# A change to a kernel

A Trainium2 kernel in raw Bass. Each change is traced through the code before it is run; then its result is given, and at the end why.

## The inputs

The reference program's inputs, by name, type and shape:

~~~text
x: float32 [64, 128, 512]
adj: float32 [128, 128]
L0_gnn_bias: float32 [128]
L1_gnn_bias: float32 [512]
L2_gnn_bias: float32 [512]
L3_gnn_W_lang: float32 [512, 512]
L3_gnn_W_grav: float32 [512, 512]
L3_gnn_W_V: float32 [512, 512]
L3_gnn_W_O: float32 [512, 512]
L3_gnn_gate_logit: float32 []
L3_gnn_log_sigma: float32 []
~~~

## The kernel

This version passes the check below. Parts that the changes do not touch are left out, as marked.

~~~python
import concourse.bass as bass
from concourse import mybir
from contextlib import ExitStack
F32 = mybir.dt.float32
F16 = mybir.dt.float16
ALU = mybir.AluOpType
ACT = mybir.ActivationFunctionType
AX = mybir.AxisListType
def gnn_kernel(nc, x, adj, bias0, bias1, bias2, w_lang, w_grav, w_v, w_o, gate_logit, log_sigma, out):
    NB, L, N = x.shape
    P = 128
    assert L == P
    T = N // P
    G = 4
    NG = NB // G
# ... lines 16 to 21 left out
    XN_SCALE = 2.0 ** 8
    ADJ_SCALE = 2.0 ** 10
    W1_SCALE = 2.0 ** 8
    XW_SCALE = 2.0 ** 6
# ... lines 26 to 30 left out
    with ctx:
        ctx.enter_context(nc.allow_non_contiguous_dma(reason="biases of one element per partition"))
        def sb(name, shape, dt):
            return ctx.enter_context(nc.sbuf_tensor(name, shape, dt))
        def sem(name):
            return ctx.enter_context(nc.semaphore(name))
        bank = [ctx.enter_context(nc.psum_tensor(f"bank{i}", [P, N], F32)) for i in range(8)]
        ident = sb("ident", [P, P], F32)
        ones = sb("ones", [P, P], F32)
# ... lines 40 to 42 left out
        adj_off = sb("adj_off", [P, P], F32)
        adj_s = sb("adj_s", [P, P], F32)
        adj_hi = sb("adj_hi", [P, P], F16)
        adj_lo = sb("adj_lo", [P, P], F16)
# ... lines 47 to 63 left out
        x_hi = sb("x_hi", [P, G, N], F16)
        x_lo = sb("x_lo", [P, G, N], F16)
        xw_hi = sb("xw_hi", [P, 2, N], F16)
        xw_lo = sb("xw_lo", [P, 2, N], F16)
        t_sb = sb("t_sb", [P, G, N], F32)
        y_f = sb("y_f", [P, G, N], F32)
        y_hi = sb("y_hi", [P, G, N], F16)
        y_lo = sb("y_lo", [P, G, N], F16)
        h_two = [sb("h_sb0", [P, G, N], F32), sb("h_sb1", [P, G, N], F32)]
# ... lines 73 to 83 left out
        expo = sb("expo", [P, N], F32)
        a_g = sb("a_g", [P, N], F32)
# ... lines 86 to 88 left out
        k_g = sb("k_g", [P, N], F32)
# ... lines 90 to 98 left out
        rstd = sb("rstd", [P, 5, G], F32)
        nmr = sb("nmr", [P, 4, G], F32)
# ... lines 101 to 105 left out
        coef = sb("coef", [P, 2, G], F32)
        xa = [x_in, xb]
        sqr = t_sb
        xn_f = y_f
        xn_hi, xn_lo = y_hi, y_lo
        ss = sb("ss", [P, G * T], F32)
        ssm = sb("ssm", [P, G * T], F32)
        rs = sb("rs", [P, 5, G * T], F32)
        s_sb = h_two[0]
        work = t3
        a_sb = o_sb
        w_stage = [y_f, t_sb, xb, x_in]
        wot = yt_hi[:, :, :, :].rearrange("p a t n -> p (a t n)").bitcast(F32).rearrange(
            "p (t n) -> p t n", t=T)
        prod_f = yt_lo[:, :, :, :].rearrange("p a t n -> p (a t n)").bitcast(F32).rearrange(
            "p (t n) -> p t n", t=T)
        an_f = prod_f
        top8 = sb("top8", [P, T, 8], F32)
        held = sb("held", [P, 2], F32)
        dcol = sb("dcol", [P, 8, T], F32)
        const_set = sem("const_set")
        small_in = sem("small_in")
        xa_in = [sem("xa_in0"), sem("xa_in1")]
        squared = sem("squared")
        x_turned = sem("x_turned")
        ss_done = sem("ss_done")
        rs_link = sem("rs_link")
        rs_sqrt = sem("rs_sqrt")
        rb_done = sem("rb_done")
        xn_done = sem("xn_done")
        xnhi_done = sem("xnhi_done")
        xnlo_done = sem("xnlo_done")
        sim_done = sem("sim_done")
        w_in = sem("w_in")
        s_copied = sem("s_copied")
        s_turned = sem("s_turned")
        s_mirrored = sem("s_mirrored")
# ... lines 143 to 165 left out
        xwhi_done = sem("xwhi_done")
        xwlo_done = sem("xwlo_done")
# ... lines 168 to 170 left out
        dve_link = sem("dve_link")
# ... lines 172 to 174 left out
        norm_ready = sem("norm_ready")
        yhi_done = sem("yhi_done")
        yf_done = sem("yf_done")
        ylo_done = sem("ylo_done")
        h_done = sem("h_done")
# ... lines 180 to 186 left out
        gram_done = sem("gram_done")
        sq_ready = sem("sq_ready")
        pe_bc = sem("pe_bc")
        dist_done = sem("dist_done")
        exp_done = sem("exp_done")
        ag_done = sem("ag_done")
        cg_ready = sem("cg_ready")
        cl_ready = sem("cl_ready")
        kg_done = sem("kg_done")
        k_done = sem("k_done")
        t3_done = sem("t3_done")
        st3_done = sem("st3_done")
        o_done = sem("o_done")
        out_sent = sem("out_sent")
        pool_link = sem("pool_link")
        RS_LINKS, DG_LINKS = 6, 9
# ... lines 203 to 209 stand in the diff
        GRAM_BANK = bank[6]
        BC_BANK = bank[7]
        MIX_N, WIDE_N, TR_N = 3 * G, 2 * T + 2 * G, T + 1
        mix_of = lambda layer, g, b: MIX_N * g + G * layer + b
        GRAV, LANG = 0, 1
        yt_of = lambda which, g, j: WIDE_N * g + T * which + j
        u_of = lambda g, b: WIDE_N * g + 2 * T + b
        ku_of = lambda g, b: WIDE_N * g + 2 * T + G + b
        def stages_before(i):
            if isinstance(i, int):
                return min(i, NG), max(i - 1, 0), max(i - 2, 0)
            return i, i - 1, i - 2
        def r_of(i, what):
            order = ["ln0", "ln3", "ln1", "lang", "ln2"]
            if isinstance(i, int):
                fronts, backs, tails = stages_before(i)
                here = {"ln0": i < NG, "ln1": i < NG, "ln2": i < NG, "lang": 1 <= i <= NG, "ln3": i >= 2}
                return 3 * fronts + backs + tails + [w for w in order if here[w]].index(what)
            return 5 * i - 3 + order.index(what)
        LINKS = (3 * 5, 17, 6)
        def links_before(i):
            if isinstance(i, int):
# ... lines 232 to 234 left out
        def bcast_mid(ap, n):
            return ap.rearrange("p (a m) -> p a m", a=1).to_broadcast([P, n, ap.shape[1]])
        def bcast_last(ap, m):
            return ap.rearrange("p (n a) -> p n a", a=1).to_broadcast([P, ap.shape[1], m])
        def tiles(ap):
            return ap.rearrange("p (t m) -> p t m", t=T)
        block = ctx.enter_context(nc.Block())
        @block.sync
        def _(eng):
# ... lines 244 to 254 left out
            with eng.Fori(1, NG // 2) as pair:
                for u in range(2):
                    eng.wait_ge(xn_done, (2 * pair + u - 1) * G)
                    eng.wait_ge(x_turned, (2 * pair + u - 1) * G)
                    load_xa(2 * pair + u, u)
# ... lines 260 to 281 left out
            with eng.Fori(2, NG - 1) as i:
                next_x(i + 1)
                store(i - 2)
            for g in range(NG - 3, NG):
                store(g)
            eng.wait_ge(out_sent, 16 * NG)
        @block.tensor
        def _(eng):
            def product3(dst, a_hi, a_lo, b_hi, b_lo, start, stop):
                eng.matmul(dst, a_hi, b_hi, start=start, stop=False)
                eng.matmul(dst, a_hi, b_lo, start=False, stop=False)
                return eng.matmul(dst, a_lo, b_hi, start=False, stop=stop)
            def turn_x(q, u, b, loads=0, first=False):
# ... lines 295 to 298 left out
                for t in range(T):
                    c = slice(t * P, (t + 1) * P)
                    last = eng.transpose(XT_BANK[b % 2][:, c], xa[u][:, b, c], ident[:, :])
                last.then_inc(x_turned, 1)
            def spread_norms(q, u, b, first=False):
# ... lines 304 to 307 left out
                for t in range(T):
                    c = b * T + t
                    last = eng.transpose(RB_BANK[b % 2][:, t * P:(t + 1) * P],
                                         rs[:, 3 + u, c:c + 1].to_broadcast([P, P]), ident[:, :])
                last.then_inc(rb_done, 1)
            def similarity(q, b, first=False, end=False):
                eng.wait_ge(xnlo_done, q * G + b + 1)
                eng.wait_ge(xnhi_done, q * G + b + 1)
                for t in range(T):
                    c = slice(t * P, (t + 1) * P)
                    r = slice(t * P, N)
                    last = product3(S_BANK[t][:, t * P:N], xn_hi[:, b, c], xn_lo[:, b, c],
                                    xn_hi[:, b, r], xn_lo[:, b, r], start=first, stop=end)
                last.then_inc(sim_done, 1)
# ... lines 322 to 339 left out
            with eng.Fori(0, NG // 2 - 1) as pair:
                sim_group(2 * pair + 1, 1, loads=pair + 2)
                sim_group(2 * pair + 2, 0, loads=pair + 2)
            sim_group(NG - 1, 1, end=True)
            for i in range(1, T):
                for j in range(i):
                    eng.wait_ge(s_copied, j + 1)
                    last = eng.transpose(bank[4 + i][:, j * P:(j + 1) * P], s_sb[:, j, i * P:(i + 1) * P], ident[:, :])
                last.then_inc(s_turned, 1)
            eng.wait_ge(w_in, 64)
            eng.wait_ge(s_copied, T)
            for f in range(T):
                if f >= 2:
                    eng.wait_ge(wot_done, f - 1)
                for e in range(T):
                    last = eng.transpose(bank[f % 2][:, e * P:(e + 1) * P],
                                         w_stage[3][:, f, e * P:(e + 1) * P], ident[:, :])
                last.then_inc(wot_turned, 1)
            eng.wait_ge(wot_done, T)
            k = 0
            for lhs, rhs in ((w_stage[1], w_stage[1]), (w_stage[0], w_stage[0]), (w_stage[2], wot)):
                for d in range(T):
                    if k >= 2:
                        eng.wait_ge(prod_hi, k - 1)
                    for e in range(T):
                        last = eng.matmul(bank[2 + k % 2][:, :], lhs[:, e, d * P:(d + 1) * P], rhs[:, e, :],
                                          start=(e == 0), stop=(e == T - 1))
                    last.then_inc(prod_done, 1)
                    k += 1
            eng.wait_ge(a_done, T)
            for t in range(T):
                for s in range(T):
                    last = eng.matmul(bank[4][:, t:t + 1], a_sb[:, s, t * P:(t + 1) * P], ones[:, 0:1],
                                      start=(s == 0), stop=(s == T - 1))
            last.then_inc(dg_done, 1)
            eng.wait_ge(dg_link, DG_LINKS)
            eng.wait_ge(s_mirrored, T - 1)
            for t in range(T):
                last = eng.transpose(bank[5][:, t * P:(t + 1) * P], dcol[:, 4, t:t + 1].to_broadcast([P, P]), ident[:, :])
            last.then_inc(db_done, 1)
            def xw(g, b, first=False):
# ... lines 381 to 391 stand in the diff
                if not first:
                    eng.wait_ge(mix_used, m - 1)
            def spread(g, b, first=False):
                n = G * g + b
                eng.wait_ge(xwlo_done, n + 1)
                mix_bank(mix_of(0, g, b), first)
                for t in range(T):
                    c = slice(t * P, (t + 1) * P)
                    last = product3(MIX_BANK[b % 2][:, :], xw_hi[:, b % 2, c], xw_lo[:, b % 2, c],
                                    an_hi[:, t, :], an_lo[:, t, :], start=(t == 0), stop=(t == T - 1))
                last.then_inc(pe_mix, 1)
            def mix(layer, g, b):
                eng.wait_ge(yhi_done, 2 * G * g + G * (layer - 1) + b + 1)
                eng.wait_ge(ylo_done, 2 * G * g + G * (layer - 1) + b + 1)
                mix_bank(mix_of(layer, g, b))
                product3(MIX_BANK[b % 2][:, :], w1_hi[:, :], w1_lo[:, :], y_hi[:, b, :], y_lo[:, b, :],
                         start=True, stop=True).then_inc(pe_mix, 1)
            def turn_h(g, par, j, first=False):
                if j == 0:
                    eng.wait_ge(h_done, G * (g + 1))
                if not first:
                    eng.wait_ge(tr_used, TR_N * g + j - (j > 0))
                for b in range(G):
                    last = eng.transpose(TR_BANK[j % 2][:, b * P:(b + 1) * P], h_two[par][:, b, j * P:(j + 1) * P],
                                         ident[:, :])
                last.then_inc(pe_tr, 1)
# ... lines 418 to 420 left out
            def yt(which, g, j, first=False):
# ... lines 422 to 426 left out
                for d in range(T):
                    last = product3(WIDE_BANK[j % 2][:, :], p_hi[:, d, c], p_lo[:, d, c], ht_hi[:, d, :], ht_lo[:, d, :],
                                    start=(d == 0), stop=(d == T - 1))
                last.then_inc(pe_wide, 1)
            def grams(which, g, first=False):
                eng.wait_ge(wide_used, yt_of(which, g, T - 1) + 1)
                if not first:
                    eng.wait_ge(gram_done, 2 * g + which)
                for b in range(G):
                    c = slice(b * P, (b + 1) * P)
                    for j in range(T):
                        last = product3(GRAM_BANK[:, c], yt_hi[:, which, j, c], yt_lo[:, which, j, c],
                                        ht_hi[:, j, c], ht_lo[:, j, c], start=(j == 0), stop=(j == T - 1))
                last.then_inc(pe_gram, 1)
            def u_product(g, b):
                wide_bank(u_of(g, b))
                c = slice(b * P, (b + 1) * P)
                for d in range(T):
                    last = product3(WIDE_BANK[b % 2][:, :], ht_hi[:, d, c], ht_lo[:, d, c], m_hi[:, d, :], m_lo[:, d, :],
                                    start=(d == 0), stop=(d == T - 1))
                last.then_inc(pe_wide, 1)
            def spread_column(which, g):
# ... lines 449 to 451 left out
                else:
                    eng.wait_ge(norm_ready, r_of(g + 1, "lang") + 1)
                    eng.wait_ge(dist_done, g + 1)
                for b in range(G):
                    col = (sq[:, 0, b:b + 1], rstd[:, 4, b:b + 1])[which]
                    last = eng.transpose(BC_BANK[:, b * P:(b + 1) * P], col.to_broadcast([P, P]), ident[:, :])
                last.then_inc(pe_bc, 1)
            def turn_k(g):
                eng.wait_ge(k_done, g + 1)
                for b in range(G):
                    c = slice(b * P, (b + 1) * P)
                    last = eng.transpose(TR_BANK[0][:, c], k_sb[:, c], ident[:, :])
                last.then_inc(pe_tr, 1)
            def ku(g, b):
                eng.wait_ge(tr_used, TR_N * (g + 1))
                wide_bank(ku_of(g, b))
                c = slice(b * P, (b + 1) * P)
                product3(WIDE_BANK[b % 2][:, :], kt_hi[:, c], kt_lo[:, c], u_hi[:, b, :], u_lo[:, b, :],
                         start=True, stop=True).then_inc(pe_wide, 1)
            def iteration(i, par, front=True, back=True, tail=True):
# ... lines 472 to 479 stand in the diff
                    if tail and b == 0:
                        turn_k(c)
                    if tail and b > 0:
                        ku(c, b - 1)
                    if back:
                        for j in TURNS[b]:
                            turn_h(g, 1 - par, j, first=first_back and j < 2)
                    if front and b + 2 < G:
                        xw(i, b + 2)
                if tail:
                    ku(c, G - 1)
                if back:
                    for j in range(T):
                        yt(GRAV, g, j, first=first_back and j < 2)
# ... lines 494 to 496 left out
                if back:
# ... lines 498 to 501 left out
                if back:
# ... lines 503 to 512 left out
                if back:
# ... lines 514 to 517 left out
                if back:
# ... lines 519 to 524 left out
            iteration(0, 0, back=False, tail=False)
            iteration(1, 1, tail=False)
            with eng.Fori(1, NG // 2) as pair:
                iteration(2 * pair, 0)
                iteration(2 * pair + 1, 1)
            iteration(NG, 0, front=False)
            iteration(NG + 1, 1, front=False, back=False)
        @block.scalar
        def _(eng):
# ... lines 534 to 541 left out
            def split_hi(q, b, first=False):
# ... lines 543 to 545 left out
                eng.activation(xn_hi[:, b, :], xn_f[:, b, :], ACT.Copy).then_inc(xnhi_done, 1)
# ... lines 547 to 559 left out
            with eng.Fori(1, NG - 1) as q:
                norm_group(q)
            norm_group(NG - 1, end=True)
            eng.wait_ge(sim_done, NB)
            for t in range(T):
                eng.activation(s_sb[:, t, t * P:N], S_BANK[t][:, t * P:N], ACT.Copy,
                               scale=1.0 / (XN_SCALE * XN_SCALE * NB)).then_inc(s_copied, 1)
            for i in range(1, T):
                eng.wait_ge(s_turned, i)
                eng.activation(s_sb[:, i, 0:i * P], bank[4 + i][:, 0:i * P], ACT.Copy).then_inc(s_mirrored, 1)
            for f in range(T):
                eng.wait_ge(wot_turned, f + 1)
                eng.activation(wot[:, :, f * P:(f + 1) * P], tiles(bank[f % 2][:, :]), ACT.Copy).then_inc(wot_done, 1)
            k = 0
            for dst, scale in ((pg_hi, P_SCALE), (pl_hi, P_SCALE), (m_hi, M_SCALE)):
                for d in range(T):
# ... lines 576 to 578 left out
                    eng.activation(prod_f[:, k % T, :], bank[2 + k % 2][:, :], ACT.Copy, scale=scale).then_inc(anhi_done, 1)
                    eng.activation(dst[:, d, :], bank[2 + k % 2][:, :], ACT.Copy, scale=scale).then_inc(prod_hi, 1)
                    k += 1
            eng.wait_ge(dg_link, 1)
            eng.activation(dcol[:, 1, :], dcol[:, 0, :], ACT.Sqrt).then_inc(dg_sqrt, 1)
            for t in range(T):
                eng.wait_ge(anf_done, t + 1)
                eng.activation(an_hi[:, t, :], an_f[:, t, :], ACT.Copy).then_inc(anhi_done, 1)
            eng.preload_act_table_set("natural_log_exp_and_others")
            eng.wait_ge(small_in, 96)
            eng.activation(gate[:, 2:3], gate[:, 0:1], ACT.Exp, scale=-1.0).then_inc(gate_exp, 1)
            eng.activation(gate[:, 3:4], gate[:, 1:2], ACT.Exp, scale=-2.0).then_inc(gate_exp, 1)
            def x_split(g, b, first=False):
                if b == 0:
                    eng.wait_ge(x3_in, 16 * (g + 1))
                if not first:
                    eng.wait_ge(pe_xw, G * (g - 1) + b + 1)
                eng.activation(x_hi[:, b, :], x_in[:, b, :], ACT.Copy).then_inc(xhi_done, 1)
            def xw_split(g, b, first=False):
# ... lines 598 to 604 stand in the diff
                eng.wait_ge(var_ready, k + 1)
                src = half_var[:, row, :] if row < 4 else sq_h[:, :]
                eng.activation(ln_v[:, row, :], src, ACT.Ln, scale=-2.0).then_inc(act_link, 1)
                eng.wait_ge(act_link, k + 1)
                eng.activation(r0[:, row, :], ln_v[:, row, :], ACT.Exp, scale=-0.5).then_inc(r0_ready, 1)
            def y_split(layer, i):
                eng.wait_ge(norm_ready, r_of(i, f"ln{layer}") + 1)
                for b in range(G):
                    eng.activation(y_hi[:, b, :], t_sb[:, b, :], ACT.Identity, bias=nmr[:, layer, b:b + 1],
                                   scale=rstd[:, layer, b:b + 1]).then_inc(yhi_done, 1)
            def turned_split(dst, k, j, scale):
                eng.wait_ge(pe_tr, k + 1)
                eng.activation(dst, TR_BANK[j % 2][:, :], ACT.Copy, scale=scale).then_inc(trhi_done, 1)
# ... lines 618 to 624 stand in the diff
                    xw_split(i, 0, first_front)
                    xw_split(i, 1, first_front)
                for b in range(G):
                    if tail and b == 0:
                        turned_split(kt_hi[:, :], TR_N * c + T, 0, K_SCALE)
                    if back:
                        for j in TURNS[b]:
# ... lines 632 to 637 stand in the diff
                    wide_split(yt_hi[:, GRAV, 0, :], yt_of(GRAV, g, 0), 0, 1.0 / P_SCALE)
                if front:
                    y_split(0, i)
                if back:
                    wide_split(yt_hi[:, GRAV, 1, :], yt_of(GRAV, g, 1), 1, 1.0 / P_SCALE)
                if tail:
                    root_of(i, "ln3")
                if back:
                    for j in range(2, T):
                        wide_split(yt_hi[:, GRAV, j, :], yt_of(GRAV, g, j), j, 1.0 / P_SCALE)
                if tail:
                    eng.wait_ge(norm_ready, r_of(i, "ln3") + 1)
                    if not (isinstance(i, int) and i == 2):
                        eng.wait_ge(out_sent, 16 * c)
                    for b in range(G):
                        eng.activation(o_sb[:, b, :], t3[:, b, :], ACT.Identity, bias=nmr[:, 3, b:b + 1],
                                       scale=rstd[:, 3, b:b + 1]).then_inc(o_done, 1)
                if front:
                    root_of(i, "ln1")
                if back:
                    eng.wait_ge(pe_gram, 2 * g + GRAV + 1)
                    eng.activation(gram[:, GRAV, :], GRAM_BANK[:, :], ACT.Copy, scale=-2.0).then_inc(gram_done, 1)
                    wide_split(yt_hi[:, LANG, 0, :], yt_of(LANG, g, 0), 0, 1.0 / P_SCALE)
                if front:
                    y_split(1, i)
                if back:
                    wide_split(yt_hi[:, LANG, 1, :], yt_of(LANG, g, 1), 1, 1.0 / P_SCALE)
                    wide_split(yt_hi[:, LANG, 2, :], yt_of(LANG, g, 2), 2, 1.0 / P_SCALE)
                    eng.wait_ge(dist_done, g + 1)
                    eng.activation(expo[:, :], dist[:, :], ACT.Exp, scale=gate[:, 5:6]).then_inc(exp_done, 1)
                    wide_split(yt_hi[:, LANG, 3, :], yt_of(LANG, g, 3), 3, 1.0 / P_SCALE)
                    wide_split(u_hi[:, 0, :], u_of(g, 0), 0, 1.0 / M_SCALE)
                    eng.wait_ge(pe_gram, 2 * g + LANG + 1)
                    eng.activation(gram[:, LANG, :], GRAM_BANK[:, :], ACT.Copy).then_inc(gram_done, 1)
                    root_of(i, "lang")
# ... lines 673 to 698 stand in the diff
                eng.wait_ge(squared, q * G + b + 1)
                if b == 0 and not (isinstance(q, int) and q == 0):
                    eng.wait_ge(rs_link, q * RS_LINKS)
                eng.tensor_reduce(ss[:, b * T:(b + 1) * T], tiles(sqr[:, b, :]), AX.X, ALU.add).then_inc(ss_done, 1)
            def norms(q, u, meanwhile=None):
                k = [0]
                def link(ins):
                    k[0] += 1
                    ins.then_inc(rs_link, 1)
                    if k[0] < RS_LINKS:
                        eng.wait_ge(rs_link, q * RS_LINKS + k[0])
                eng.wait_ge(ss_done, G * (q + 1))
                link(eng.tensor_scalar(ssm[:, :], ss[:, :], 1e-24, None, ALU.max))
                if meanwhile:
                    meanwhile()
# ... lines 714 to 717 left out
                link(eng.tensor_scalar(rs[:, 2, :], rs[:, 2, :], -0.5 * XN_SCALE, 1.5 * XN_SCALE, ALU.mult, ALU.add))
# ... lines 719 to 740 left out
            with eng.Fori(0, NG // 2 - 1) as pair:
                norm_group(2 * pair + 1, 1)
                norm_group(2 * pair + 2, 0)
            norm_group(NG - 1, 1, end=True)
# ... lines 745 to 758 left out
            with eng.Fori(1, TOP_ROUNDS) as r:
# ... lines 760 to 776 left out
            dg(eng.tensor_scalar(dcol[:, 0, :], bank[4][:, 0:T], 2.0 ** -110, None, ALU.max))
            dg(eng.tensor_scalar(dcol[:, 6, :], bank[4][:, 0:T], 0.0, None, ALU.is_gt))
# ... lines 779 to 782 left out
            dg(eng.tensor_scalar(dcol[:, 3, :], dcol[:, 3, :], -0.5, 1.5, ALU.mult, ALU.add))
# ... lines 784 to 789 left out
            for t in range(T):
                eng.scalar_tensor_tensor(out=an_f[:, t, :], in0=a_sb[:, t, :], scalar=dcol[:, 5, t:t + 1],
                                         in1=bank[5][:, :], op0=ALU.mult, op1=ALU.mult).then_inc(anf_done, 1)
# ... lines 793 to 795 left out
            eng.wait_ge(gate_exp, 2)
            eng.tensor_scalar(gate[:, 4:5], gate[:, 2:3], 1.0, None, ALU.add).then_inc(gate_done, 1)
            eng.tensor_scalar(gate[:, 5:6], gate[:, 3:4], -0.5, None, ALU.mult).then_inc(gate_done, 1)
            eng.wait_ge(gate_done, 2)
            eng.reciprocal(gate[:, 6:7], gate[:, 4:5]).then_inc(gate_done, 1)
            eng.wait_ge(gate_done, 3)
            eng.tensor_scalar(gate[:, 7:8], gate[:, 6:7], -1.0, 1.0, ALU.mult, ALU.add).then_inc(gate_done, 1)
            eng.wait_ge(gate_done, 4)
            def iteration(i, par, front=True, back=True, tail=True):
                g, c = i - 1, i - 2
                base = links_before(i)
                k = [0]
                def link(ins):
                    k[0] += 1
                    ins.then_inc(dve_link, 1)
# ... lines 811 to 817 stand in the diff
                    eng.wait_ge(pe_mix, m + 1)
                    if layer == 0:
# ... lines 820 to 826 stand in the diff
                def measure(layer, b):
                    eng.wait_ge(mix_used, mix_of(layer, i, b) + 1)
                    eng.bn_stats(stats[:, layer, b, :], t_sb[:, b, :]).then_inc(stat_done, 1)
                def two_sums(layer, b):
                    add_up(layer, b)
                    add_up(layer, b + 1)
                    measure(layer, b)
                    measure(layer, b + 1)
                def refine(row, what, source):
                    eng.wait_ge(r0_ready, r_of(i, what) + 1)
                    link(eng.tensor_tensor(r_t[:, row, :], r0[:, row, :], r0[:, row, :], ALU.mult))
                    link(eng.tensor_tensor(r_t[:, row, :], r_t[:, row, :], source, ALU.mult))
                    return eng.scalar_tensor_tensor(out=rstd[:, row, :], in0=r_t[:, row, :], scalar=1.5,
                                                    in1=r0[:, row, :], op0=ALU.add, op1=ALU.mult)
                def layer_norm(layer):
                    what = f"ln{layer}"
                    if layer < 3:
                        eng.wait_ge(stat_done, mix_of(layer, i, G - 1) + 1)
                    else:
                        eng.wait_ge(st3_done, G * c + G)
                    eng.memset(held[:, 1:2], 0.0)
                    for b in range(G):
                        ins = eng.bn_aggr(mv[:, layer, b, :], stats[:, layer, b, :])
                    link(ins)
                    eng.tensor_scalar(half_var[:, layer, :], mv[:, layer, :, 1], LN_EPS, -0.5, ALU.add, ALU.mult).then_inc(var_ready, 1)
                    link(refine(layer, what, half_var[:, layer, :]))
# ... lines 853 to 863 stand in the diff
                                             op0=ALU.mult, op1=ALU.subtract).then_inc(tr_used, 1)
                def wide_rest(dst, hi, k, j, scale):
                    eng.wait_ge(widehi_done, (WIDE_N - G) * g + k + 1)
                    eng.scalar_tensor_tensor(out=dst, in0=WIDE_BANK[j % 2][:, :], scalar=scale, in1=hi,
                                             op0=ALU.mult, op1=ALU.subtract).then_inc(wide_used, 1)
                def yt_rest(which, j):
                    wide_rest(yt_lo[:, which, j, :], yt_hi[:, which, j, :], T * which + j, j, 1.0 / P_SCALE)
                def u_rest(b):
                    wide_rest(u_lo[:, b, :], u_hi[:, b, :], 2 * T + b, b, 1.0 / M_SCALE)
                def squares(which):
                    eng.wait_ge(gram_done, 2 * g + which + 1)
                    link(eng.tensor_tensor(tiles(diag[:, :]), tiles(gram[:, which, :]), bcast_mid(ident[:, :], G), ALU.mult))
                    ins = eng.tensor_reduce(sq[:, which, :], tiles(diag[:, :]), AX.X, ALU.add)
                    if which == GRAV:
                        ins.then_inc(sq_ready, 1)
# ... lines 879 to 881 left out
                def last_sum(b):
                    w = ku_of(c, b)
                    eng.wait_ge(pe_wide, w + 1)
                    if not (isinstance(i, int) and i == 2):
                        eng.wait_ge(o_done, G * (c - 1) + b + 1)
                    eng.scalar_tensor_tensor(out=t3[:, b, :], in0=WIDE_BANK[b % 2][:, :], scalar=1.0 / K_SCALE,
                                             in1=h_two[par][:, b, :], op0=ALU.mult, op1=ALU.add).then_inc(wide_used, 1)
# ... lines 889 to 893 left out
                if tail:
                    eng.wait_ge(cl_ready, c + 1)
                    link(eng.tensor_tensor(tiles(k_l[:, :]), tiles(a_l[:, :]), bcast_last(coef[:, 1, :], P), ALU.mult))
                    eng.wait_ge(kg_done, c + 1)
                    eng.tensor_tensor(k_sb[:, :], k_l[:, :], k_g[:, :], ALU.add).then_inc(k_done, 1)
                for b in range(G):
                    if front:
                        add_up(0, b)
                        measure(0, b)
                    if tail and b == 0:
                        turned_rest(kt_lo[:, :], kt_hi[:, :], TR_N * c + T, 0, K_SCALE)
                    if tail and b > 0:
                        last_sum(b - 1)
                    if back:
                        for j in TURNS[b]:
                            turned_rest(ht_lo[:, j, :], ht_hi[:, j, :], TR_N * g + j, j, 1.0)
                    if front and b + 2 < G:
                        xw_rest(b + 2)
                if tail:
                    last_sum(G - 1)
                if front:
# ... lines 915 to 923 stand in the diff
                    layer_norm(3)
                if back:
                    yt_rest(GRAV, 2)
                    yt_rest(GRAV, 3)
                if front:
                    two_sums(1, 0)
                    two_sums(1, 2)
                    layer_norm(1)
# ... lines 932 to 940 stand in the diff
                    link(eng.scalar_tensor_tensor(out=diag[:, :], in0=BC_BANK[:, :], scalar=-0.5, in1=gram[:, GRAV, :],
                                                  op0=ALU.mult, op1=ALU.add))
                    link(eng.scalar_tensor_tensor(out=tiles(dist[:, :]), in0=bcast_last(sq[:, 0, :], P), scalar=-0.5,
                                                  in1=tiles(diag[:, :]), op0=ALU.mult, op1=ALU.add))
                    eng.tensor_scalar(dist[:, :], dist[:, :], 0.0, None, ALU.max).then_inc(dist_done, 1)
                    yt_rest(LANG, 2)
                    yt_rest(LANG, 3)
                    eng.wait_ge(ag_done, g + 1)
                    link(eng.tensor_reduce(deg[:, 0, :], tiles(a_g[:, :]), AX.X, ALU.add))
                    link(eng.tensor_scalar(deg_c[:, 0, :], deg[:, 0, :], NORM_EPS, None, ALU.max))
                    link(eng.reciprocal(inv_deg[:, 0, :], deg_c[:, 0, :]))
                    eng.tensor_scalar(coef[:, 0, :], inv_deg[:, 0, :], gate[:, 7:8], None, ALU.mult).then_inc(cg_ready, 1)
                    u_rest(0)
                    squares(LANG)
                    eng.tensor_scalar(sq_h[:, :], sq[:, 1, :], NORM_EPS * NORM_EPS, -0.5, ALU.max, ALU.mult).then_inc(var_ready, 1)
                    link(eng.scalar_tensor_tensor(out=tiles(a_l[:, :]), in0=tiles(gram[:, LANG, :]), scalar=0.0,
                                                  in1=bcast_mid(adj_off[:, :], G), op0=ALU.max, op1=ALU.mult))
                    link(refine(4, "lang", sq_h[:, :]))
                    eng.tensor_copy(r_t[:, 4, 0:1], rstd[:, 4, 0:1]).then_inc(norm_ready, 1)
                    if front:
                        two_sums(2, 0)
                    u_rest(1)
# ... lines 963 to 971 stand in the diff
                    link(eng.tensor_reduce(deg[:, 1, :], tiles(a_l[:, :]), AX.X, ALU.add))
                    link(eng.tensor_tensor(deg_r[:, :], deg[:, 1, :], rstd[:, 4, :], ALU.mult))
                    link(eng.tensor_scalar(deg_c[:, 1, :], deg_r[:, :], NORM_EPS, None, ALU.max))
                    link(eng.reciprocal(inv_deg[:, 1, :], deg_c[:, 1, :]))
                    eng.scalar_tensor_tensor(out=coef[:, 1, :], in0=inv_deg[:, 1, :], scalar=gate[:, 6:7],
                                             in1=rstd[:, 4, :], op0=ALU.mult, op1=ALU.mult).then_inc(cl_ready, 1)
                    u_rest(3)
                elif front:
# ... lines 980 to 988 stand in the diff
            iteration(1, 1, tail=False)
            iteration(2, 0)
            iteration(3, 1)
            with eng.Fori(2, NG // 2) as pair:
                iteration(2 * pair, 0)
                iteration(2 * pair + 1, 1)
            iteration(NG, 0, front=False)
            iteration(NG + 1, 1, front=False, back=False)
        @block.gpsimd
        def _(eng):
            eng.memset(zeros[:, :], 0.0).then_inc(const_set, 1)
            eng.memset(ones[:, :], 1.0).then_inc(const_set, 1)
            eng.wait_ge(const_set, 2)
            eng.affine_select(out=ident[:, :], in_=zeros[:, :], compare_op=ALU.not_equal, fill=1.0, base=0,
                              pattern=[[-1, P]], channel_multiplier=1).then_inc(const_set, 1)
            eng.affine_select(out=not_eye[:, :], in_=ones[:, :], compare_op=ALU.not_equal, fill=0.0, base=0,
# ... lines 1005 to 1009 left out
            with eng.Fori(0, NG) as q:
# ... lines 1011 to 1029 left out
            made(eng.tensor_tensor(adj_off[:, :], adj_sb[:, :], not_eye[:, :], ALU.mult))
            made(eng.tensor_scalar(adj_s[:, :], adj_sb[:, :], ADJ_SCALE, 0.0, ALU.mult, ALU.add))
            made(eng.tensor_copy(adj_hi[:, :], adj_s[:, :]))
            eng.tensor_tensor(adj_lo[:, :], adj_s[:, :], adj_hi[:, :], ALU.subtract).then_inc(adj_made, 1)
            made(eng.tensor_tensor(w1_f[:, :], adj_sb[:, :], adj_sb[:, :], ALU.mult))
            made(eng.tensor_tensor(w1_f[:, :], w1_f[:, :], ident[:, :], ALU.add))
            made(eng.tensor_scalar(w1_f[:, :], w1_f[:, :], W1_SCALE, 0.0, ALU.mult, ALU.add))
            made(eng.tensor_copy(w1_hi[:, :], w1_f[:, :]))
            eng.tensor_tensor(w1_lo[:, :], w1_f[:, :], w1_hi[:, :], ALU.subtract).then_inc(adj_made, 1)
            k2 = 0
            for hi, lo in ((pg_hi, pg_lo), (pl_hi, pl_lo), (m_hi, m_lo)):
                for d in range(T):
                    eng.wait_ge(prod_hi, k2 + 1)
                    eng.tensor_tensor(lo[:, d, :], prod_f[:, k2 % T, :], hi[:, d, :], ALU.subtract).then_inc(prod_lo, 1)
                    k2 += 1
            def x_rest(g, b, first=False):
                if not first:
                    eng.wait_ge(mix_used, mix_of(0, g - 1, b) + 1)
                eng.wait_ge(xhi_done, G * g + b + 1)
# ... lines 1049 to 1073 stand in the diff
            with eng.Fori(1, NG - 1) as i:
                iteration(i)
            iteration(NG - 1, prep=False)
            iteration(NG, front=False)
_INS = ['x', 'adj', 'L0_gnn_bias', 'L1_gnn_bias', 'L2_gnn_bias', 'L3_gnn_W_lang', 'L3_gnn_W_grav', 'L3_gnn_W_V',
        'L3_gnn_W_O', 'L3_gnn_gate_logit', 'L3_gnn_log_sigma']
_OUT = (64, 128, 512)
def kernel(**inputs):
    import numpy as np
    import concourse.bacc as bacc
    from concourse.bass_utils import run_bass_kernel_spmd as run
    nc = bacc.Bacc("TRN2", target_bir_lowering=False, num_devices=1)
    arrays, args = {}, []
    for name in _INS:
        a = np.asarray(inputs[name])
        if a.ndim == 0:
            a = a.reshape(1, 1)
        a = np.ascontiguousarray(a)
        arrays[f"in_{name}"] = a
# ... lines 1093 to 1097 left out
~~~

## The check

Each version is built for the chip and then run in the instruction-level simulator with its race detector on. The run must end, and the outputs must be finite and agree with the reference within bounds. A version can fail by a data race, a semaphore race, a deadlock, NaN or inf, wrong values, a read of memory that it has not written, or a refusal by the build. The simulator fills memory that was never written with NaN and refuses most reads of bytes that still belong to an earlier tile. The race detector takes semaphore waits and drains, with what follows from them, as order. Queue order serves between TensorE's matmuls and transposes, except in the row-tile case below; on another engine it does not order a compute instruction's write after an earlier compute instruction's read, whatever the distance. It also counts as data races, when nothing orders them, two engines on one PSUM bank and 32-partition quadrant, reads included; two matmuls from different row tiles of one tiling mode into one bank and quadrant; and two Pool instructions in which different Q7 cores both read or both write the same 16 partitions, the cores being counted from each operand's start partition. A wait on an engine's compute instruction covers its earlier compute instructions. Most reads of SBUF or PSUM bytes last written under another tensor's name are refused, padding included.

## Change 1, to the kernel above

~~~diff
--- before.py
+++ after.py
@@ -203,7 +203,7 @@
         S_BANK = bank[0:4]
         XT_BANK = [bank[4], bank[7]]
         RB_BANK = [bank[5], bank[6]]
-        XW_BANK = bank[0]
+        XW_BANK = [bank[0], bank[6]]
         MIX_BANK = [bank[1], bank[2]]
         WIDE_BANK = [bank[3], bank[4]]
         TR_BANK = [bank[5], bank[7]]
@@ -381,11 +381,13 @@
                 n = G * g + b
                 eng.wait_ge(xhi_done, n + 1)
                 eng.wait_ge(xlo_done, n + 1)
-                if not first:
-                    eng.wait_ge(xwlo_done, n)
+                if b >= 2:
+                    eng.wait_ge(xwlo_done, n - 1)
+                if b == 1 and not first:
+                    eng.wait_ge(gram_done, 2 * (g - 1))
                 for t in range(T):
                     c = slice(t * P, (t + 1) * P)
-                    last = product3(XW_BANK[:, c], x_hi[:, b, c], x_lo[:, b, c], adj_hi[:, :], adj_lo[:, :],
+                    last = product3(XW_BANK[b % 2][:, c], x_hi[:, b, c], x_lo[:, b, c], adj_hi[:, :], adj_lo[:, :],
                                     start=True, stop=True)
                 last.then_inc(pe_xw, 1)
             def mix_bank(m, first=False):
@@ -472,8 +474,8 @@
                 g, c = i - 1, i - 2
                 first_front, first_back = front and not back and not tail, back and not tail
                 if front:
-                    xw(i, 0, first=first_front)
-                    xw(i, 1)
+                    xw(i, 0)
+                    xw(i, 1, first=not tail)
                 for b in range(G):
                     if front:
                         spread(i, b, first=first_front and b < 2)
@@ -598,7 +600,7 @@
                 eng.wait_ge(pe_xw, G * g + b + 1)
                 if not first:
                     eng.wait_ge(pe_mix, mix_of(0, g, b - 2) + 1 if b >= 2 else mix_of(0, g - 1, b + 2) + 1)
-                eng.activation(xw_hi[:, b % 2, :], XW_BANK[:, :], ACT.Copy, scale=XW_SCALE / ADJ_SCALE).then_inc(xwhi_done, 1)
+                eng.activation(xw_hi[:, b % 2, :], XW_BANK[b % 2][:, :], ACT.Copy, scale=XW_SCALE / ADJ_SCALE).then_inc(xwhi_done, 1)
             def root_of(i, what):
                 row = {"ln0": 0, "ln1": 1, "ln2": 2, "ln3": 3, "lang": 4}[what]
                 k = r_of(i, what)
@@ -618,7 +620,10 @@
             def wide_split(dst, w, j, scale):
                 eng.wait_ge(pe_wide, w + 1)
                 eng.activation(dst, WIDE_BANK[j % 2][:, :], ACT.Copy, scale=scale).then_inc(widehi_done, 1)
-            def iteration(i, front=True, back=True, tail=True, prep=True):
+            def h_row(par, b):
+                eng.activation(h_two[par][:, b, :], t_sb[:, b, :], ACT.Identity, bias=nmr[:, 2, b:b + 1],
+                               scale=rstd[:, 2, b:b + 1]).then_inc(h_done, 1)
+            def iteration(i, par, front=True, back=True, tail=True, prep=True):
                 g, c = i - 1, i - 2
                 first_front = front and not back and not tail
                 if front:
@@ -632,6 +637,9 @@
                             turned_split(ht_hi[:, j, :], TR_N * g + j, j, 1.0)
                     if front and b + 2 < G:
                         xw_split(i, b + 2)
+                if front and prep:
+                    for b in range(G):
+                        x_split(i + 1, b)
                 if front:
                     root_of(i, "ln0")
                 if back:
@@ -673,26 +681,30 @@
                     wide_split(u_hi[:, 1, :], u_of(g, 1), 1, 1.0 / M_SCALE)
                 if front:
                     root_of(i, "ln2")
-                if front and prep:
-                    x_split(i + 1, 0)
-                    x_split(i + 1, 1)
                 if back:
                     wide_split(u_hi[:, 2, :], u_of(g, 2), 2, 1.0 / M_SCALE)
-                if front and prep:
-                    x_split(i + 1, 2)
-                    x_split(i + 1, 3)
+                if front:
+                    eng.wait_ge(norm_ready, r_of(i, "ln2") + 1)
+                    for b in range(2):
+                        h_row(par, b)
                 if back:
                     wide_split(u_hi[:, 3, :], u_of(g, 3), 3, 1.0 / M_SCALE)
+                if front:
+                    for b in range(2, G):
+                        h_row(par, b)
             for b in range(G):
                 x_split(0, b, first=True)
-            iteration(0, back=False, tail=False)
-            iteration(1, tail=False)
-            iteration(2)
-            with eng.Fori(3, NG - 1) as i:
-                iteration(i)
-            iteration(NG - 1, prep=False)
-            iteration(NG, front=False)
-            iteration(NG + 1, front=False, back=False)
+            iteration(0, 0, back=False, tail=False)
+            iteration(1, 1, tail=False)
+            iteration(2, 0)
+            iteration(3, 1)
+            with eng.Fori(2, NG // 2 - 1) as pair:
+                iteration(2 * pair, 0)
+                iteration(2 * pair + 1, 1)
+            iteration(NG - 2, 0)
+            iteration(NG - 1, 1, prep=False)
+            iteration(NG, 0, front=False)
+            iteration(NG + 1, 1, front=False, back=False)
         @block.vector
         def _(eng):
             def sum_squares(q, b):
@@ -811,7 +823,7 @@
                     eng.wait_ge(dve_link, base + k[0])
                 def xw_rest(b):
                     eng.wait_ge(xwhi_done, G * i + b + 1)
-                    eng.scalar_tensor_tensor(out=xw_lo[:, b % 2, :], in0=XW_BANK[:, :], scalar=XW_SCALE / ADJ_SCALE,
+                    eng.scalar_tensor_tensor(out=xw_lo[:, b % 2, :], in0=XW_BANK[b % 2][:, :], scalar=XW_SCALE / ADJ_SCALE,
                                              in1=xw_hi[:, b % 2, :], op0=ALU.mult, op1=ALU.subtract).then_inc(xwlo_done, 1)
                 def add_up(layer, b):
                     m = mix_of(layer, i, b)
@@ -820,7 +832,7 @@
                         eng.wait_ge(xb_done, G * i + b + 1)
                         scale, other = 1.0 / (XW_SCALE * AN_SCALE), xb[:, b, :]
                     else:
-                        eng.wait_ge(yhi_done, 2 * G * i + G * (layer - 1) + b + 1)
+                        eng.wait_ge(ylo_done, 2 * G * i + G * (layer - 1) + b + 1)
                         scale, other = 1.0 / W1_SCALE, (bias1_row, bias2_row)[layer - 1][:, :]
                     eng.scalar_tensor_tensor(out=t_sb[:, b, :], in0=MIX_BANK[b % 2][:, :], scalar=scale,
                                              in1=other, op0=ALU.mult, op1=ALU.add).then_inc(mix_used, 1)
@@ -853,11 +865,6 @@
                     link(eng.scalar_tensor_tensor(out=nmr[:, layer, :], in0=mv[:, layer, :, 0], scalar=-1.0,
                                                   in1=rstd[:, layer, :], op0=ALU.mult, op1=ALU.mult))
                     eng.tensor_copy(r_t[:, layer, 0:1], rstd[:, layer, 0:1]).then_inc(norm_ready, 1)
-                def y_full(layer, b):
-                    if not (isinstance(i, int) and i == 0 and layer == 0):
-                        eng.wait_ge(ylo_done, 2 * G * i + G * (layer - 1) + b + 1)
-                    eng.tensor_scalar(y_f[:, b, :], t_sb[:, b, :], rstd[:, layer, b:b + 1], nmr[:, layer, b:b + 1],
-                                      ALU.mult, ALU.add).then_inc(yf_done, 1)
                 def turned_rest(dst, hi, n, j, scale):
                     eng.wait_ge(trhi_done, n + 1)
                     eng.scalar_tensor_tensor(out=dst, in0=TR_BANK[j % 2][:, :], scalar=scale, in1=hi,
@@ -915,9 +922,6 @@
                     layer_norm(0)
                 if back:
                     yt_rest(GRAV, 0)
-                if front:
-                    for b in range(G):
-                        y_full(0, b)
                 if back:
                     yt_rest(GRAV, 1)
                 if tail:
@@ -932,9 +936,6 @@
                 if back:
                     squares(GRAV)
                     yt_rest(LANG, 0)
-                if front:
-                    for b in range(G):
-                        y_full(1, b)
                 if back:
                     yt_rest(LANG, 1)
                     eng.wait_ge(pe_bc, 2 * g + 1)
@@ -963,9 +964,6 @@
                     if front:
                         two_sums(2, 2)
                         layer_norm(2)
-                        for b in range(G):
-                            eng.tensor_scalar(h_two[par][:, b, :], t_sb[:, b, :], rstd[:, 2, b:b + 1],
-                                              nmr[:, 2, b:b + 1], ALU.mult, ALU.add).then_inc(h_done, 1)
                     u_rest(2)
                     eng.wait_ge(pe_bc, 2 * g + 2)
                     link(eng.tensor_tensor(a_l[:, :], BC_BANK[:, :], a_l[:, :], ALU.mult))
@@ -980,9 +978,6 @@
                     two_sums(2, 0)
                     two_sums(2, 2)
                     layer_norm(2)
-                    for b in range(G):
-                        eng.tensor_scalar(h_two[par][:, b, :], t_sb[:, b, :], rstd[:, 2, b:b + 1], nmr[:, 2, b:b + 1],
-                                          ALU.mult, ALU.add).then_inc(h_done, 1)
                 want = LINKS[0] * front + LINKS[1] * back + LINKS[2] * tail
                 assert k[0] == want, (k[0], want, front, back)
             iteration(0, 0, back=False, tail=False)
@@ -1049,25 +1044,28 @@
                 eng.tensor_tensor(x_lo[:, b, :], x_in[:, b, :], x_hi[:, b, :], ALU.subtract).then_inc(xlo_done, 1)
                 eng.tensor_scalar(xb[:, b, :], x_in[:, b, :], 1.0, bias0_col[:, :], ALU.mult, ALU.add).then_inc(xb_done, 1)
             def y_rest(layer, i):
+                eng.wait_ge(norm_ready, r_of(i, f"ln{layer}") + 1)
                 for b in range(G):
                     n = 2 * G * i + G * layer + b
+                    eng.tensor_scalar(y_f[:, b, :], t_sb[:, b, :], rstd[:, layer, b:b + 1], nmr[:, layer, b:b + 1],
+                                      ALU.mult, ALU.add).then_inc(yf_done, 1)
                     eng.wait_ge(yf_done, n + 1)
                     eng.wait_ge(yhi_done, n + 1)
                     eng.tensor_tensor(y_lo[:, b, :], y_f[:, b, :], y_hi[:, b, :], ALU.subtract).then_inc(ylo_done, 1)
             def iteration(i, front=True, back=True, prep=True):
                 g = i - 1
-                if front:
-                    y_rest(0, i)
-                    y_rest(1, i)
-                if back:
-                    eng.wait_ge(exp_done, g + 1)
-                    eng.tensor_tensor(tiles(a_g[:, :]), tiles(expo[:, :]), bcast_mid(adj_off[:, :], G), ALU.mult).then_inc(ag_done, 1)
-                if back:
-                    eng.wait_ge(cg_ready, g + 1)
-                    eng.tensor_tensor(tiles(k_g[:, :]), tiles(a_g[:, :]), bcast_last(coef[:, 0, :], P), ALU.mult).then_inc(kg_done, 1)
                 if front and prep:
                     for b in range(G):
                         x_rest(i + 1, b)
+                if front:
+                    y_rest(0, i)
+                    y_rest(1, i)
+                if back:
+                    eng.wait_ge(exp_done, g + 1)
+                    eng.tensor_tensor(tiles(a_g[:, :]), tiles(expo[:, :]), bcast_mid(adj_off[:, :], G), ALU.mult).then_inc(ag_done, 1)
+                if back:
+                    eng.wait_ge(cg_ready, g + 1)
+                    eng.tensor_tensor(tiles(k_g[:, :]), tiles(a_g[:, :]), bcast_last(coef[:, 0, :], P), ALU.mult).then_inc(kg_done, 1)
             for b in range(G):
                 x_rest(0, b, first=True)
             iteration(0, back=False)
~~~

### Trace

1. The diff, in order.
 - `XW_BANK` becomes `[bank[0], bank[6]]`; bank 6 is also `GRAM_BANK`, and earlier `RB_BANK[1]`.
 - `xw` swaps its `xwlo_done` wait for `n - 1` when `b >= 2`, and adds a `gram_done` wait at `b == 1`.
 - The PE `iteration` passes `first=not tail` to `xw(i, 1)`.
 - `xw_split` reads `XW_BANK[b % 2]`.
 - ScalarE gains `h_row` (writes `h_two`, increments `h_done`) and `par`. Its `x_split(i + 1, b)` moves ahead of `root_of(i, "ln0")`, and its loop is re-split into pairs.
 - VectorE: `xw_rest` uses the new bank, `add_up` waits on `ylo_done`, and `y_full` and the `h_two` writes go.
 - Pool: `y_rest` now waits on `norm_ready` and writes `y_f` itself; `x_rest(i + 1)` moves to the front of `iteration`.

2. Bank 0 and bank 6 within one group. For group 1, n = 4..7. `xw(1, 2)` (n = 6) waits `xwlo_done` 5, which is the b = 0 read by VectorE; that instruction waited on `xwhi_done`, so ScalarE's read is covered too. `xw(1, 3)` waits 6, covering b = 1. `xw(1, 0)` overwrites bank 0 after `spread(0, 2)` on the same queue waited for `xwlo_done` 3. These close.

3. Could `xw` and `grams` collide in bank 6? `grams` in iteration i follows `spread(i, 3)`, which waits `xwlo_done` 4i+4, so both readers of `xw(i, 3)` are done. In the other direction, `xw(i, 1)` waits `gram_done` 2(i-1). After iteration i-1, ScalarE has copied the Gram bank for g = 0..i-2, twice each, which gives exactly 2(i-1). Iterations 0 and 1 skip the wait, and no Gram product precedes them. The setup use of bank 6 in `s_turned` is covered by `eng.wait_ge(s_mirrored, T - 1)` on the PE queue.

4. `h_row` writes `h_two[par]`. Earlier readers are `last_sum` (VectorE, iteration i) and `turn_h` (PE, iteration i-1). `norm_ready` for ln2 is incremented after `last_sum` in VectorE's stream, and a wait covers earlier instructions. ScalarE's `turned_split` waited on `pe_tr`. For r_of the arguments here are literals 0, 1, 2, 3, then `2 * pair` from 4, where 5i-3 holds.

5. `t_sb` after `h_row`: is the next write, `add_up(0, b)` of i+1, ordered? It waits `pe_mix` for `spread(i + 1, b)`, which waits `xwlo_done`, behind `xwhi_done` from `xw_split(i + 1, b)`, queued on ScalarE after all `h_row` of i. For layers 1 and 2, the `ylo_done` wait covers Pool's `y_f` read of the row and, through Pool's `yhi_done` wait, ScalarE's read. Ordered.

6. The moved `x_split(i + 1, b)` waits `pe_xw` 4i+b+1, so the PE's read of `x_hi` is over; `xw` had itself waited `xlo_done`, so Pool's read is over as well. The reload of `x_in` is issued on lines left out. On the printed lines, `next_x(i + 1)` precedes `store(i - 2)`, so no cycle through `o_done` appears.

7. Pool's moved `x_rest(i + 1, b)` waits `mix_used` for `mix_of(0, i, b)` and `xhi_done` 4(i+1)+b+1. Both come from work in iteration i that precedes ln0 and needs no Pool work of that iteration. No deadlock here.

8. Pool's new wait is `eng.wait_ge(norm_ready, r_of(i, f"ln{layer}") + 1)`. Which forms of i reach it? Pool runs `iteration(0, back=False)`, then `with eng.Fori(1, NG - 1) as i`, then literal NG-1. The loop variable is not an int, so `r_of` returns `5 * i - 3 + order.index(what)`.

9. Values of that formula. At i = 2, ln0 gives 7; the integer branch gives 3·2 + 1 + 0 = 7. They agree, and so do later trips. At i = 1, ln0 gives 5 - 3 + 0 = 2, but the integer branch gives 3·1 + 0 + 0 + 0 = 3. The reason is that iteration 0 has three norms, and iteration 1 has no ln3. So Pool waits `norm_ready` >= 3 on its first trip, where 4 is needed. For ln1 the loop form gives 4 and the integer form 3 + 1 = 4, so that wait is right.

10. Does the value 3 arrive early? VectorE's `iteration(0, 0, ...)` increments `norm_ready` for ln0, ln1 and ln2, reaching 3 at its end. ln0 of group 1 makes it 4. Pool can therefore pass in iteration 1 before `layer_norm(0)` of group 1.

11. Does another Pool wait hold it back? Before `y_rest(0, 1)`, Pool runs `x_rest(2, 0..3)`, waiting `mix_used` through `mix_of(0, 1, 3) + 1` and `xhi_done` up to 12. The first proves `t_sb` of layer 0 written. The second comes from ScalarE's `x_split(2, 3)`, placed before `root_of(1, "ln0")`. Neither follows VectorE's `rstd[:, 0, :]` or `nmr[:, 0, :]` writes.

12. The first instruction after the short wait reads `rstd[:, 0, 0:1]` and `nmr[:, 0, 0:1]` for b = 0. The `yf_done` and `yhi_done` waits come after it. Rows b = 1..3 are rescued, because `yhi_done` 9 follows ScalarE's correct wait (its i is the literal 1). Row 0 is not: VectorE's `refine(0, ...)` write of `rstd` and the following `nmr` write have no order against Pool's read. The removed `y_full` ran on VectorE after `layer_norm`, so this dependence is new.

13. Other loops using `r_of`: the PE's and VectorE's start at i = 2 and 4, ScalarE's at 4. Only Pool's starts at 1. The new Pool op has fp32 SBUF operands and touches no PSUM; the Trainium skill's PSUM page forbids GpSimd only PSUM operands.

14. Weighing: banks, `h_two`, `t_sb` and the moved x work are closed. The Pool wait one count short on trip 1 leaves `rstd`/`nmr` of group 1, layer 0, read at b = 0 with no order to their write. Stale scales could also give wrong values later, but the race detector should meet the unordered pair first. The forecast is a data race.

Verdict before the run: it fails with a data race (chance of passing: 4 in 100).

### Result

The version failed with a data race.

~~~text
RaceCondition: Single-core race (core 0)
WRITE(rstd) without proper synchronization with prior op READ(rstd) which is Pool instruction #160, but this WRITE is only synchronized with Pool instructions through #151.
Prior Instruction I-6428 :  PL TensorScalarPtr wait:S[norm_ready]>=R[Pool_tmp_6425] out=[dt.float32@y_f_set:[[2048, 128], [1, 512]]] in=[dt.float32@t_sb_set:[[2048, 128], [1, 512]], dt.float32@rstd_set:[[20, 128], [1, 1]], dt.float32@nmr_set:[[16, 128], [1, 1]]] op0=AluOpType.mult reverse0=False op1=AluOpType.add reverse1=False apply_transpose=False is_tensor_scalar_addr=False is_scalar_tensor_tensor=False is_tensor_tensor_scan=False negate_second_output=False  update:S[yf_done]++1
Current Instruction I-4510 : DVE TensorScalarPtr wait:S[dve_link]>=18 out=[dt.float32@rstd_set:[[20, 128], [1, 4]]] in=[dt.float32@r_t_set:[[20, 128], [1, 4]], 1.5, dt.float32@r0_set:[[20, 128], [1, 4]]] op0=AluOpType.add reverse0=False op1=AluOpType.mult reverse1=False apply_transpose=False is_tensor_scalar_addr=False is_scalar_tensor_tensor=True is_tensor_tensor_scan=False negate_second_output=False  update:S[dve_link]++1
~~~

## Why change 1 failed

Another version passed the same check. Against the failing version:

~~~diff
--- before.py
+++ after.py
@@ -122,6 +122,7 @@
         an_f = prod_f
         top8 = sb("top8", [P, T, 8], F32)
         held = sb("held", [P, 2], F32)
+        pool_held = sb("pool_held", [P, 1], F32)
         dcol = sb("dcol", [P, 8, T], F32)
         const_set = sem("const_set")
         small_in = sem("small_in")
@@ -830,6 +831,8 @@
                     eng.wait_ge(pe_mix, m + 1)
                     if layer == 0:
                         eng.wait_ge(xb_done, G * i + b + 1)
+                        if not (isinstance(i, int) and i == 0):
+                            eng.wait_ge(h_done, G * (i - 1) + b + 1)
                         scale, other = 1.0 / (XW_SCALE * AN_SCALE), xb[:, b, :]
                     else:
                         eng.wait_ge(ylo_done, 2 * G * i + G * (layer - 1) + b + 1)
@@ -1045,6 +1048,7 @@
                 eng.tensor_scalar(xb[:, b, :], x_in[:, b, :], 1.0, bias0_col[:, :], ALU.mult, ALU.add).then_inc(xb_done, 1)
             def y_rest(layer, i):
                 eng.wait_ge(norm_ready, r_of(i, f"ln{layer}") + 1)
+                eng.tensor_tensor(pool_held[:, :], ones[:, 0:1], ones[:, 0:1], ALU.mult)
                 for b in range(G):
                     n = 2 * G * i + G * layer + b
                     eng.tensor_scalar(y_f[:, b, :], t_sb[:, b, :], rstd[:, layer, b:b + 1], nmr[:, layer, b:b + 1],
@@ -1069,7 +1073,8 @@
             for b in range(G):
                 x_rest(0, b, first=True)
             iteration(0, back=False)
-            with eng.Fori(1, NG - 1) as i:
+            iteration(1)
+            with eng.Fori(2, NG - 1) as i:
                 iteration(i)
             iteration(NG - 1, prep=False)
             iteration(NG, front=False)
~~~

Pool's loop `with eng.Fori(1, NG - 1) as i`, which the change left as it was, now passes a non-int to `r_of` through the new wait in `y_rest`, which returns `5 * i - 3 + order.index(what)`. For `ln0` at i = 1 that is 2, so `y_rest` waits for `norm_ready` >= 3. VectorE's iteration 0 already supplies three (ln0, ln1, ln2). The integer branch gives 3, hence a wait for 4: iteration 1 has no ln3, so for `ln0` the loop formula holds only from i = 2.

Pool therefore reads `rstd` before group 1's norm. The writer waits `dve_link` >= 18, which is 15 links of iteration 0 plus 3, so it is the `rstd` write in `refine` of iteration 1's `layer_norm(0)`. Pool #160 is likely `y_rest(0, 1)` at b = 0: eight `x_rest` instructions follow #151, the last `y_lo` of group 0.

The cure is `iteration(1)` before `Fori(2, NG - 1)`: a literal 1 waits for 4, and i = 2 for 8. The other hunks without this one: not run. In the passing kernel `y_full` read `rstd` on VectorE after `layer_norm`, and Pool waited on `yf_done`.

The deciding rule, that the wait relied on must not be met before an increment that covers the producer's write, comes from the code. A chip would be harmed: the Trainium skill's architecture page says engines order only through semaphores, so row 0 may be scaled by group 0's statistics.

The trace in hindsight. Steps 8 to 12 decided it: the loop form of `r_of` at i = 1, the wait for 3 where 4 is needed, and the absence of any other Pool wait before the b = 0 read that follows VectorE's `rstd` and `nmr` writes. The message settles that doubt, with the Pool read taken before VectorE's `rstd` write. Step 5 found `t_sb` ordered through `xwhi_done`; the passing version adds an `h_done` wait there, whose need was not run alone. Step 6 left the reload of `x_in` to lines left out.

To carry over. When a wait moves into a runtime loop whose count comes from a formula separate from the literal-index branch, evaluate both at the loop's first trip. The steady-state formula may be short while the pipeline is still filling.
